# A change to a kernel

A Trainium2 kernel in raw Bass. Each change is traced through the code before it is run; then its result is given, and at the end why.

## The inputs

From the reference program:

~~~python
kernel_name = 'mk_gnn_resnorm_d4_gnn_r32_3aa79d'
~~~

The reference program's inputs, by name, type and shape:

~~~text
x: float32 [3125, 64]
src: int32 [103125]
dst: int32 [103125]
edge_type_8: int32 [103125]
L0_gnn_rel_weight: float32 [8, 4, 64, 64]
L0_gnn_attn_vec: float32 [8, 4, 64]
L0_gnn_rel_emb: float32 [8, 64]
L1_gnn_W: float32 [64, 64]
L1_gnn_b: float32 [64]
L2_gnn_weight: float32 [64, 64]
L2_gnn_bias: float32 [64]
~~~

## The kernel

This version passes the check below. Parts that the changes do not touch are left out, as marked.

~~~python
from contextlib import ExitStack
import concourse.bass as bass
from concourse import mybir
P = 128
F32 = mybir.dt.float32
F16 = mybir.dt.float16
BF16 = mybir.dt.bfloat16
I32 = mybir.dt.int32
ALU = mybir.AluOpType
ACT = mybir.ActivationFunctionType
X = mybir.AxisListType.X
N, D = 3125, 64
E = 103125
R, H = 8, 4
NT = -(-N // P)
# ... lines 16 to 18 left out
PAIR = 2 * P
PAIR_ROWS = 408
EP = PAIR_ROWS * PAIR
WIN = 8
WINS = -(-N // WIN)
BLOCKS = EP // P
PI, PC = 108, 4
ITEMS = PI * PC
COLS = 2 * ITEMS
CI, CC = 100, 12
CITEMS = CI * CC
assert ITEMS >= -(-E // PAIR) + NT - 1 and ITEMS - (NT - 1) < PAIR_ROWS + 1
assert CITEMS >= -(-E // P) + WINS - 1 and CITEMS - 1 - (WINS - 1) < BLOCKS
NODE = D + 1 + R * H
HEAD = D + 2
MSG = H * HEAD
OUTC = MSG + 1
# ... lines 36 to 39 left out
def wait(eng, sem, value):
    eng.wait_ge(sem, value)
    eng.nop(nofuse=True)
def chain(eng, sem, start=0):
    count = [start]
    def step(ins):
        count[0] += 1
        ins.then_inc(sem, 1)
        eng.wait_ge(sem, count[0])
        return ins
    return step
class Scope:
# ... lines 52 to 57 left out
    def sb(self, name, shape, dt=F32):
        return self.ctx.enter_context(self.nc.sbuf_tensor(f"{self.name}_{name}", shape, dt))
    def ps(self, name, shape, dt=F32):
        return self.ctx.enter_context(self.nc.psum_tensor(f"{self.name}_{name}", shape, dt))
    def sem(self, name):
        return self.ctx.enter_context(self.nc.semaphore(f"{self.name}_{name}"))
    def block(self):
        return self.ctx.enter_context(self.nc.Block())
def atanh_ratio_vector(v, eng, n2, t, w1, w2, out, n2_ready, norm_ready, ratio_ready, log_ready, k):
    v(eng.tensor_scalar(n2, n2, 1e-20, None, ALU.max))
    eng.sem_inc(n2_ready, 1)
# ... lines 69 to 74 left out
    eng.sem_inc(ratio_ready, 1)
# ... lines 76 to 92 left out
def layer_norm_vector(v, eng, x, sq, st, var_ready, root_ready, k):
    mean, var = st[:, 0, :], st[:, 1, :]
    bc = lambda a: a.unsqueeze(2).to_broadcast([P, NT, D])
# ... lines 96 to 101 left out
    eng.sem_inc(var_ready, 1)
# ... lines 103 to 108 left out
def constants(nc, g):
    with Scope(nc, "const") as s:
        filled, made = s.sem("filled"), s.sem("made")
        block = s.block()
        @block.gpsimd
        def _(pool):
# ... lines 115 to 118 left out
            pool.iota(g.count[:], [[1, P]], base=0, channel_multiplier=0,
                      allow_small_or_imprecise_dtypes=True).then_inc(made, 1)
            pool.iota(g.count_b[:], [[1, 2 * P]], base=0, channel_multiplier=0,
# ... lines 122 to 128 left out
def stage_edges(nc, g, src, dst, et):
    with Scope(nc, "stage") as s:
        pad_dst, pad_zero = s.sb("pad_dst", [1, EP - E], I32), s.sb("pad_zero", [1, EP - E], I32)
        filled, stored, x_cleared = s.sem("filled"), s.sem("stored"), s.sem("x_cleared")
# ... lines 133 to 150 left out
def walk(nc, g, s, name, row_len, lanes, cols, tile, tiles, unit):
    last_rows = EP // row_len
    lr, lc = 102, EP // row_len // 102
    last = s.sb(f"{name}_last", [lr, lc], I32)
    lastf = s.sb(f"{name}_lastf", [lr, lc])
    edge = s.sb(f"{name}_edge", [P, tiles - 1])
    below = s.sb(f"{name}_below", [lr, lc, tiles - 1], BF16)
    start = s.sb(f"{name}_start", [P, tiles - 1])
    number = s.sb(f"{name}_number", [lanes, cols])
    past = s.sb(f"{name}_past", [lanes, cols, tiles - 1], BF16)
    tile_of, row_of = s.sb(f"{name}_tile_of", [lanes, cols]), s.sb(f"{name}_row_of", [lanes, cols])
    row_int = s.sb(f"{name}_row_int", [lanes, cols], I32)
    tile_int = s.sb(f"{name}_tile_int", [lanes, cols], I32)
    starts = s.ps(f"{name}_starts", [P, 512])
    with Scope(nc, f"{name}_walk") as w:
        loaded, counted, compared, summed, own = (w.sem(n) for n in ("loaded", "counted", "compared", "summed", "own"))
        block = w.block()
        @block.sync
        def _(sp):
            ends = g.flat_dst.rearrange("(a b n) -> a b n", a=lr, n=row_len)
            sp.dma_start(last[:], ends[:, :, row_len - 1], allow_slow_non_contiguous=True).then_inc(loaded, 16)
        @block.gpsimd
        def _(pool):
            pool.iota(edge[:], [[tile, tiles - 1]], base=tile, channel_multiplier=0,
                      allow_small_or_imprecise_dtypes=True).then_inc(counted, 1)
            pool.iota(number[:], [[lanes, cols]], base=0, channel_multiplier=1,
                      allow_small_or_imprecise_dtypes=True).then_inc(counted, 1)
        @block.tensor
        def _(pe):
            pe.wait_ge(compared, 1)
            for c in range(lc):
                m = pe.matmul(starts[:, 0:tiles - 1], g.ones_b[0:lr, :], below[:, c, :], start=(c == 0), stop=(c == lc - 1))
            m.then_inc(summed, 1)
        @block.vector
        def _(dve):
            v = chain(dve, own)
            v(dve.memset(g.ones_b[:], 1.0))
            dve.wait_ge(loaded, 16)
            dve.wait_ge(counted, 2)
            v(dve.tensor_copy(lastf[:], last[:]))
            v(dve.tensor_tensor(below[:], lastf[:].unsqueeze(2).to_broadcast([lr, lc, tiles - 1]),
                                edge[0:lr, :].unsqueeze(1).to_broadcast([lr, lc, tiles - 1]), ALU.is_lt))
            dve.sem_inc(compared, 1)
            v(dve.tensor_scalar(start[:], edge[:], 1.0 / tile, None, ALU.mult))
            dve.wait_ge(summed, 1)
            v(dve.tensor_tensor(start[:], start[:], starts[:, 0:tiles - 1], ALU.add))
            v(dve.tensor_tensor(past[:], number[:].unsqueeze(2).to_broadcast([lanes, cols, tiles - 1]),
                                start[0:lanes, :].unsqueeze(1).to_broadcast([lanes, cols, tiles - 1]), ALU.is_ge))
# ... lines 199 to 203 left out
def gather_rows(nc, g, name, flats, outs, row_int, lanes, cols, row_len, tile_int, tile_dram):
    with Scope(nc, f"{name}_rows") as w:
        landed, stored = w.sem("landed"), w.sem("stored")
        block = w.block()
        @block.gpsimd
        def _(pool):
            for flat, out in zip(flats, outs):
                for c in range(cols):
                    pool.indirect_dma_start(
                        out=out[:, c, :], out_offset=None, in_=flat.rearrange("(r n) -> r n", n=row_len),
                        in_offset=bass.IndirectOffsetOnAxis(ap=row_int[:, c:c + 1], axis=0)).then_inc(landed, 16)
            pool.wait_ge(landed, 16 * len(flats) * cols)
        @block.sync
        def _(sp):
            sp.dma_start(tile_dram[0:lanes * cols].rearrange("(c p) -> p c", p=lanes), tile_int[:],
                         allow_slow_non_contiguous=True).then_inc(stored, 16)
            sp.wait_ge(stored, 16)
def items_layer0(nc, g):
    with Scope(nc, "it0") as s:
        tile_of, tile_int, row_int = walk(nc, g, s, "it0", PAIR, PI, PC, P, NT, 1.0)
        rows = [s.sb(n, [PI, PC, PAIR], I32) for n in ("src", "dst", "et")]
        gather_rows(nc, g, "it0", (g.flat_src, g.flat_dst, g.flat_et), rows, row_int, PI, PC, PAIR, tile_int, g.tile0_dram)
        srcf, dstf, etf, lane, key, w = (s.sb(n, [PI, PC, PAIR]) for n in ("srcf", "dstf", "etf", "lane", "key", "w"))
        guard = s.sb("guard", [1, 2])
        turned = [s.ps(f"turned{k}", [P, PC, P]) for k in range(2)]
        with Scope(nc, "it0b") as q:
            own, ready, turn, copied, stored = (q.sem(n) for n in ("own", "ready", "turn", "copied", "stored"))
            block = q.block()
            jobs = [(srcf, g.src_col), (etf, g.msg_col), (lane, g.lane_col), (w, g.et_col)]
            @block.vector
            def _(dve):
                v = chain(dve, own)
                v(dve.memset(guard[:], -1.0))
                v(dve.memset(g.lane_col[:, COLS:], -1.0))
# ... lines 238 to 240 left out
                for c in range(PC):
                    v(dve.tensor_scalar(key[:, c, 0:1], tile_of[:, c:c + 1], float(P), None, ALU.mult))
                    v(dve.tensor_scalar(lane[:, c, :], dstf[:, c, :], key[:, c, 0:1], None, ALU.subtract))
                v(dve.tensor_scalar(key[:], lane[:], 0.0, None, ALU.is_ge))
                v(dve.scalar_tensor_tensor(key[:], lane[:], float(P), key[:], ALU.is_lt, ALU.mult))
                v(dve.scalar_tensor_tensor(key[:], dstf[:], 1.0, key[:], ALU.add, ALU.mult))
                dve.sem_inc(ready, 1)
                n = 0
                for _, col in jobs:
                    for k in range(2):
                        n += 1
                        dve.wait_ge(turn, n)
                        dve.tensor_copy(col[:, 0:COLS].rearrange("p (c i k) -> p c i k", c=PC, k=2)[:, :, :, k],
                                        turned[k][:, :, 0:PI]).then_inc(copied, 1)
                dve.wait_ge(copied, n)
            @block.tensor
            def _(pe):
                pe.wait_ge(ready, 1)
                n = 0
                for arr, _ in jobs:
                    for k in range(2):
                        if n >= 2:
                            pe.wait_ge(copied, n - 1)
# ... lines 264 to 268 left out
            def _(sp):
                sp.wait_ge(ready, 1)
                sp.dma_start(g.key_dram[1:1 + ITEMS * PAIR].rearrange("(c p n) -> p c n", c=PC, n=PAIR), key[:]).then_inc(stored, 16)
                ends = g.key_dram[0:2 + ITEMS * PAIR].rearrange("(a n) -> a n", a=1)
                sp.dma_start(ends[:, 0:1], guard[:, 0:1]).then_inc(stored, 16)
                sp.dma_start(ends[:, 1 + ITEMS * PAIR:2 + ITEMS * PAIR], guard[:, 1:2]).then_inc(stored, 16)
                sp.wait_ge(stored, 48)
def node_table(nc, g, attn_vec, xT, factor):
    with Scope(nc, "node") as s:
# ... lines 278 to 282 left out
        loaded, own, turn, turned, dots, table, stored, n2_ready, norm_ready, ratio_ready, log_ready = (
            s.sem(n) for n in ("loaded", "own", "turn", "turned", "dots", "table", "stored", "n2_ready", "norm_ready",
# ... lines 285 to 289 left out
        def _(sp):
            sp.dma_start(av[:], attn_vec.rearrange("r h d -> (r h) d")).then_inc(loaded, 16)
# ... lines 292 to 295 left out
        def _(pe):
            pe.wait_ge(loaded, 16)
# ... lines 298 to 313 left out
        def _(dve):
            v = chain(dve, own)
# ... lines 316 to 324 left out
            v(dve.tensor_copy(g.node[:, :, D:D + 1], n2[:].unsqueeze(2)))
# ... lines 326 to 330 left out
            dve.sem_inc(table, 1)
            atanh_ratio_vector(v, dve, n2[:], t[:], w1[:], w2[:], factor[:], n2_ready, norm_ready, ratio_ready, log_ready, 1)
def message_table(nc, g, rel_weight, xT, factor):
    with Scope(nc, "msg") as s:
# ... lines 335 to 337 left out
        row = s.sb("row", [P, 2, R * H, HEAD])
        pm = [s.ps(f"pm{k}", [P, R * H, D]) for k in range(2)]
        loaded, own, product, squared, m2_ready, root, tanh_done, row_ready = (
            s.sem(n) for n in ("loaded", "own", "product", "squared", "m2_ready", "root", "tanh_done", "row_ready"))
        row_stored = [s.sem(f"row_stored{b}") for b in range(2)]
        block = s.block()
        @block.sync
        def _(sp):
            sp.dma_start(w[:], rel_weight.rearrange("r h i o -> i r h o")).then_inc(loaded, 16)
# ... lines 347 to 354 left out
        def _(pe):
            pe.wait_ge(loaded, 16)
# ... lines 357 to 376 left out
        def _(dve):
            v = chain(dve, own)
            v(dve.memset(row[:, :, :, D + 1:HEAD], 1.0))
            for i in range(NT):
# ... lines 381 to 386 left out
                dve.sem_inc(m2_ready, 1)
# ... lines 388 to 398 left out
                v(dve.tensor_copy(row[:, b, :, D:D + 1], lam[:, b].unsqueeze(2)))
                v(dve.tensor_tensor(row[:, b, :, 0:D], pm[b][:], coef[:, b].unsqueeze(2).to_broadcast([P, R * H, D]), ALU.mult))
                dve.sem_inc(row_ready, 1)
def edge_products(nc, g, a):
    with Scope(nc, "prod") as s:
        idx = s.sb("idx", [P, 2, 4], I32)
        xs = s.sb("xs", [P, 2, 4, NODE])
        oh = s.sb("oh", [P, 2, 4, P], BF16)
# ... lines 407 to 412 left out
        landed = [s.sem(f"landed{k}") for k in range(2)]
        idx_ready, slot_free, oh_ready, turn, ohT_ready, xd_ready, sq_taken, own = (
            s.sem(n) for n in ("idx_ready", "slot_free", "oh_ready", "turn", "ohT_ready", "xd_ready", "sq_taken", "own"))
        primed = s.sem("primed")
        tiles = s.sb("tiles", [1, ITEMS], I32)
        block = s.block()
        STEPS = COLS // 4
        OWN = 8
        @block.sync
        def _(sp):
            sp.dma_start(tiles[:], g.tile0_dram[0:ITEMS].rearrange("(a n) -> a n", a=1)).then_inc(primed, 16)
            sp.wait_ge(primed, 16)
        @block.gpsimd
        def _(pool):
            with pool.Fori(0, STEPS // 2) as turn_of_two:
                it = turn_of_two * 2
                for k in range(2):
                    wait(pool, slot_free, it + k + 1)
                    pool.tensor_copy(idx[:, k, :], g.src_col[:, bass.ds((it + k) * 4, 4)]).then_inc(idx_ready, 1)
                    wait(pool, idx_ready, it + k + 1)
                    for j in range(4):
                        pool.indirect_dma_start(
                            out=xs[:, k, j, :], out_offset=None, in_=g.node_dram[:, :],
                            in_offset=bass.IndirectOffsetOnAxis(ap=idx[:, k, j:j + 1], axis=0)).then_inc(landed[k], 16)
        @block.tensor
        def _(pe):
            pe.wait_ge(primed, 16)
            with pe.Fori(0, STEPS // 2) as turn_of_two:
                it = turn_of_two * 2
                for k in range(2):
                    wait(pe, oh_ready, it + k + 1)
                    for j in range(4):
                        m = pe.transpose(turned[k][:, j, :], oh[:, k, j, :], g.ident_b[:])
                    m.then_inc(turn, 1)
                    wait(pe, ohT_ready, it + k + 1)
                    for j in range(2):
                        tile = pe.value_load(tiles[0:1, bass.ds((it + k) * 2 + j, 1)], min_val=0, max_val=NT - 1)
                        for h in range(2):
                            m = pe.matmul(xd[k][:, 2 * j + h, 0:NODE], ohT[:, k, 2 * j + h, :],
                                          g.node[:, bass.ds(tile, 1), :].rearrange("p a d -> p (a d)"), start=True, stop=True)
                    m.then_inc(xd_ready, 1)
        @block.scalar
        def _(act):
            with act.Fori(0, STEPS // 2) as turn_of_two:
                it = turn_of_two * 2
                for k in range(2):
                    wait(act, turn, it + k + 1)
                    act.copy(ohT[:, k], turned[k][:]).then_inc(ohT_ready, 1)
                    wait(act, landed[k], it * 32 + 64)
                    act.copy(a.s2[:, bass.ds((it + k) * 4, 4)], xs[:, k, :, D]).then_inc(sq_taken, 1)
        @block.vector
        def _(dve):
            def one_hot(slot, cols):
                dve.tensor_tensor(oh[:, slot], g.count[:].unsqueeze(1).to_broadcast([P, 4, P]),
                                  g.lane_col[:, cols].unsqueeze(2).to_broadcast([P, 4, P]), ALU.is_equal).then_inc(oh_ready, 1)
            dve.sem_inc(slot_free, 2)
            one_hot(0, slice(0, 4))
            with dve.Fori(0, STEPS // 2) as turn_of_two:
                it = turn_of_two * 2
                for k in range(2):
                    base = (it + k) * OWN
                    cols = bass.ds((it + k) * 4, 4)
                    one_hot(1 - k, bass.ds((it + k) * 4 + 4, 4))
                    dve.tensor_tensor(rel[:, k], g.count[:, 0:R].unsqueeze(1).to_broadcast([P, 4, R]),
                                      g.et_col[:, cols].unsqueeze(2).to_broadcast([P, 4, R]), ALU.is_equal).then_inc(own, 1)
                    wait(dve, landed[k], it * 32 + 64)
                    wait(dve, own, base + 1)
                    picked = rel[:, k].unsqueeze(3).to_broadcast([P, 4, R, H])
# ... lines 481 to 483 left out
                    wait(dve, own, base + 2)
                    dve.tensor_reduce(a.ps[:, cols, :], ws[:, k].rearrange("p j (r h) -> p j h r", r=R), X,
                                      ALU.add).then_inc(own, 1)
                    wait(dve, xd_ready, it + k + 1)
# ... lines 488 to 491 left out
                    wait(dve, own, base + 4)
                    dve.tensor_reduce(a.gram[:, cols], prod[:, k], X, ALU.add).then_inc(own, 1)
                    wait(dve, own, base + 5)
                    dve.tensor_reduce(a.pd[:, cols, :], wd[:, k].rearrange("p j (r h) -> p j h r", r=R), X,
                                      ALU.add).then_inc(own, 1)
                    dve.tensor_copy(a.d2[:, cols], xd[k][:, :, D]).then_inc(own, 1)
                    wait(dve, sq_taken, it + k + 1)
                    wait(dve, own, base + 8)
                    dve.sem_inc(slot_free, 1)
def edge_weights(nc, g, a):
    with Scope(nc, "wts") as s:
        w0, w1, w2, w3 = (s.sb(n, [P, COLS]) for n in ("w0", "w1", "w2", "w3"))
        own, n2_ready, norm_ready, ratio_ready, log_ready = (
            s.sem(n) for n in ("own", "n2_ready", "norm_ready", "ratio_ready", "log_ready"))
# ... lines 506 to 511 left out
        def _(dve):
            v = chain(dve, own)
# ... lines 514 to 522 left out
            v(dve.tensor_tensor(a.ps[:], a.ps[:], w0[:].unsqueeze(2).to_broadcast([P, COLS, H]), ALU.mult))
            v(dve.tensor_tensor(a.pd[:], a.pd[:], w1[:].unsqueeze(2).to_broadcast([P, COLS, H]), ALU.mult))
# ... lines 525 to 534 left out
            v(dve.tensor_tensor(a.ps[:], a.ps[:], w3[:].unsqueeze(2).to_broadcast([P, COLS, H]), ALU.mult))
# ... lines 536 to 538 left out
    with Scope(nc, "scan") as s:
# ... lines 540 to 548 left out
        loaded, turn, taken, own, ends_ready, endsT, carry_ready, carried, ex_ready, back, backed = (
            s.sem(n) for n in ("loaded", "turn", "taken", "own", "ends_ready", "endsT", "carry_ready", "carried",
# ... lines 551 to 553 left out
        def _(sp):
            for d, k in enumerate((kp, kc, kn)):
                sp.dma_start(k[:], g.key_dram[d:d + PI * SEQ].rearrange("(q n) -> q n", n=SEQ)).then_inc(loaded, 16)
# ... lines 557 to 591 left out
        def _(dve):
            v = chain(dve, own)
# ... lines 594 to 600 left out
            dve.wait_ge(loaded, 48)
# ... lines 602 to 605 left out
            v(dve.memset(carry[:], BIG))
            for d, (brk, src, out) in enumerate(((kp, sc, fwd), (kn, fwd, bwd))):
                flip = (lambda t: t) if d == 0 else (lambda t: t[:, ::-1])
                last = SEQ - 1 if d == 0 else 0
                for h in range(H):
                    v(dve.tensor_tensor_scan(flip(out[:, h, :]), flip(brk[:]), flip(src[:, h, :]), BIG, ALU.add, ALU.max))
                v(dve.tensor_copy(ends[:, 2 * d, :], out[:, :, last]))
                v(dve.tensor_reduce(ends[:, 2 * d + 1, 0:1], brk[:], X, ALU.min))
                v(dve.tensor_copy(ends[:, 2 * d + 1, 1:H], ends[:, 2 * d + 1, 0:1].to_broadcast([PI, H - 1])))
                dve.sem_inc(ends_ready, 1)
                dve.wait_ge(endsT, d + 1)
                v(dve.tensor_copy(chainT[:, 2 * d:2 * d + 2, :], pe_ends[0:H, 0:2 * P].rearrange("p (b n) -> p b n", b=2)[:, :, 0:PI]))
                to = carry[:, 0, 1:PI + 1] if d == 0 else carry[:, 1, 0:PI]
                v(dve.tensor_tensor_scan(flip(to), flip(chainT[:, 2 * d + 1, :]), flip(chainT[:, 2 * d, :]), BIG, ALU.add, ALU.max))
                dve.sem_inc(carry_ready, 1)
                dve.wait_ge(carried, d + 1)
                v(dve.tensor_copy(cin[:, d, :], pe_ends[0:PI, 256:256 + H]))
                for h in range(H):
                    v(dve.tensor_tensor_scan(flip(out[:, h, :]), flip(brk[:]), flip(src[:, h, :]), cin[:, d, h:h + 1], ALU.add, ALU.max))
            v(dve.tensor_tensor(sc[:], sc[:], bwd[:], ALU.subtract))
            dve.sem_inc(carry_ready, 1)
            n = 0
            for h in range(H):
                for q in range(0, 8, 4):
                    dve.wait_ge(back, n + 1)
                    out = g.ex[:].rearrange("p (q m) h -> p m q h", m=8)[:, q:q + 4, :, h]
                    dve.tensor_copy(out, turned[n % 2][:, :, 0:PI]).then_inc(backed, 1)
                    n += 1
# ... lines 634 to 650 stand in the diff
            sp.dma_start(tiles[:, 2:], g.tile0_dram[0:ITEMS].rearrange("(a n) -> a n", a=1)).then_inc(primed, 16)
# ... lines 652 to 673 stand in the diff
                                          start=(h == 0), stop=(h == 1))
# ... lines 675 to 711 stand in the diff
        sq = s.sb("sq", [P, NT, D])
        sq4 = s.sb("sq4", [P, NT, D])
        h_new = s.sb("h_new", [P, NT, D])
        inv, den, coef, n2, t, w1, w2, f = (s.sb(n, [P, NT, H]) for n in ("inv", "den", "coef", "n2", "t", "w1", "w2", "f"))
        a2, nrm, th = (s.sb(n, [P, NT]) for n in ("a2", "nrm", "th"))
        st = s.sb("st", [P, 2, NT])
        own, n2_ready, norm_ready, ratio_ready, log_ready, a2_ready, root, tanh_done, var_ready, root_ready, shrink_ready = (
            s.sem(n) for n in ("own", "n2_ready", "norm_ready", "ratio_ready", "log_ready", "a2_ready", "root",
                               "tanh_done", "var_ready", "root_ready", "shrink_ready"))
        block = s.block()
        heads = g.sums[:, :, 0:MSG].rearrange("p t (h c) -> p t h c", h=H)
        @block.scalar
        def _(act):
            atanh_ratio_scalar(act, n2[:], t[:], w1[:], n2_ready, norm_ready, ratio_ready, log_ready, 1)
            act.wait_ge(n2_ready, 2)
            act.activation(w1[:], n2[:], ACT.Sqrt).then_inc(shrink_ready, 1)
            act.wait_ge(a2_ready, 1)
            act.activation(nrm[:], a2[:], ACT.Sqrt).then_inc(root, 1)
            act.wait_ge(root, 1)
            act.activation(th[:], nrm[:], ACT.Tanh, scale=0.1).then_inc(tanh_done, 1)
            layer_norm_scalar(act, st, var_ready, root_ready, 1)
        @block.vector
        def _(dve):
            v = chain(dve, own)
            v(dve.tensor_scalar(inv[:], heads[:, :, :, D + 1], 0.5, None, ALU.max))
            v(dve.reciprocal(inv[:], inv[:]))
            v(dve.tensor_tensor(den[:], heads[:, :, :, D], inv[:], ALU.mult))
            v(dve.tensor_scalar(den[:], den[:], 1e-06, None, ALU.add))
            v(dve.reciprocal(coef[:], den[:]))
            v(dve.tensor_tensor(coef[:], coef[:], inv[:], ALU.mult))
            for h in range(H):
                v(dve.tensor_tensor(sq[:], heads[:, :, h, 0:D], coef[:, :, h:h + 1].to_broadcast([P, NT, D]), ALU.mult))
# ... lines 744 to 747 left out
            dve.sem_inc(n2_ready, 1)
# ... lines 749 to 752 left out
            bc = lambda a, h: a[:, :, h:h + 1].to_broadcast([P, NT, D])
            v(dve.tensor_tensor(h_new[:], heads[:, :, 0, 0:D], bc(coef, 0), ALU.mult))
            for h in range(1, H):
                v(dve.tensor_tensor(sq[:], heads[:, :, h, 0:D], bc(coef, h), ALU.mult))
                v(dve.tensor_tensor(h_new[:], h_new[:], sq[:], ALU.add))
            v(dve.tensor_tensor(sq[:], h_new[:], h_new[:], ALU.mult))
            v(dve.tensor_reduce(a2[:], sq[:], X, ALU.add))
            v(dve.tensor_scalar(a2[:], a2[:], 1e-20, None, ALU.max))
            dve.sem_inc(a2_ready, 1)
            dve.wait_ge(tanh_done, 1)
            v(dve.reciprocal(a2[:], nrm[:]))
            v(dve.scalar_tensor_tensor(a2[:], a2[:], 10.0, th[:], ALU.mult, ALU.mult))
            v(dve.tensor_tensor(h_new[:], h_new[:], a2[:].unsqueeze(2).to_broadcast([P, NT, D]), ALU.mult))
            v(dve.tensor_tensor(g.x[:], g.x[:], h_new[:], ALU.add))
            v(dve.tensor_copy(g.deg_in[:], g.sums[:, :, MSG]))
            layer_norm_vector(v, dve, g.x[:], sq[:], st, var_ready, root_ready, 1)
def items_matrix(nc, g):
    if True:
        lo_col, cell_col, tiles = g.lo_col, g.cell_col, g.tiles1
        with Scope(nc, "cmi") as q:
            tile_of, tile_int, row_int = walk(nc, g, q, "cmi", P, CI, CC, WIN, WINS, float(WIN))
            rows = [q.sb(n, [CI, CC, P], I32) for n in ("src", "dst")]
            lane_of, tile_src = q.sb("lane_of", [CI, CC, P], I32), q.sb("tile_src", [CI, CC, P], I32)
            gather_rows(nc, g, "cmi", (g.flat_src, g.flat_dst), rows, row_int, CI, CC, P, tile_int, g.tile1_dram)
            lof, hif, win, inside = (q.sb(n, [CI, CC, P]) for n in ("lof", "hif", "win", "inside"))
            turned = [q.ps(f"turned{k}", [P, 4, P]) for k in range(2)]
            own, ready, turn, copied, loaded, zeroed = (q.sem(n) for n in ("own", "ready", "turn", "copied", "loaded", "zeroed"))
            block = q.block()
# ... lines 781 to 792 stand in the diff
                v(dve.tensor_copy(hif[:], tile_src[:]))
                v(dve.tensor_scalar(tile_of[:], tile_of[:], float(WIN), None, ALU.mult))
                v(dve.tensor_copy(win[:], rows[1][:]))
                v(dve.tensor_tensor(win[:], win[:], tile_of[:].unsqueeze(2).to_broadcast([CI, CC, P]), ALU.subtract))
                v(dve.scalar_tensor_tensor(hif[:], hif[:], float(WIN), win[:], ALU.mult, ALU.add))
                v(dve.tensor_scalar(inside[:], win[:], 0.0, None, ALU.is_ge))
                v(dve.scalar_tensor_tensor(inside[:], win[:], float(WIN), inside[:], ALU.is_lt, ALU.mult))
                v(dve.scalar_tensor_tensor(hif[:], hif[:], 1.0, inside[:], ALU.add, ALU.mult))
                v(dve.tensor_scalar(hif[:], hif[:], -1.0, None, ALU.add))
                dve.sem_inc(ready, 1)
                n = 0
                for _, col in jobs:
                    for c in range(0, CC, 4):
                        n += 1
                        dve.wait_ge(turn, n)
                        dve.tensor_copy(col[:, c * CI:(c + 4) * CI].rearrange("p (c i) -> p c i", c=4),
                                        turned[(n - 1) % 2][:, :, 0:CI]).then_inc(copied, 1)
                dve.wait_ge(copied, n)
            @block.tensor
            def _(pe):
                pe.wait_ge(ready, 1)
                n = 0
                for arr, _ in jobs:
                    for c in range(0, CC, 4):
                        if n >= 2:
                            pe.wait_ge(copied, n - 1)
                        for j in range(4):
                            m = pe.transpose(turned[n % 2][:, j, 0:CI], arr[:, c + j, :], g.ident[0:CI, 0:CI])
                        m.then_inc(turn, 1)
                        n += 1
def count_matrix(nc, g):
    with Scope(nc, "cmb") as s:
        S = 4
        CELLS = NT * WIN
        lane = s.sb("lane", [P, 2, S, P], BF16)
        cell = s.sb("cell", [P, 2, S, CELLS], BF16)
        cell_now, lane_now = s.sb("cell_now", [P, 2 * S]), s.sb("lane_now", [P, 2 * S])
        lanes_ready = s.sem("lanes_ready")
        got = s.sb("got", [P, 2, S, CELLS], F16)
        part = [s.ps(f"part{k}", [P, 2, 512]) for k in range(4)]
        own, cleared, lane_ready, cell_ready, part_ready, part_taken, got_added, copied = (
            s.sem(n) for n in ("own", "cleared", "lane_ready", "cell_ready", "part_ready", "part_taken", "got_added", "copied"))
        zeroed = s.sem("zeroed")
        block = s.block()
        ROUNDS = CITEMS // (2 * S)
        @block.gpsimd
        def _(pool):
            for i in range(NT // 2, NT):
                m = pool.memset(g.matrix[:, i, :].bitcast(F32), 0.0)
            m.then_inc(zeroed, 1)
        @block.tensor
        def _(pe):
            pe.sem_inc(part_ready, 2)
            with pe.Fori(0, ROUNDS) as r:
                for k in range(2):
                    wait(pe, cell_ready, r * 2 + k + 1)
                    wait(pe, part_taken, r * 2 + k + 1)
                    for j in range(S):
                        m = pe.matmul(part[2 * k + j // 2][:, j % 2, 0:CELLS], lane[:, k, j, :], cell[:, k, j, :],
                                      start=True, stop=True)
                    m.then_inc(part_ready, 1)
# ... lines 854 to 868 stand in the diff
            for i in range(NT // 2):
# ... lines 870 to 892 stand in the diff
                dve.tensor_copy(lane_now[:], g.lo_col[:, bass.ds(r * 2 * S, 2 * S)]).then_inc(own, 1)
# ... lines 894 to 906 stand in the diff
        own, ready, root, summed = s.sem("own"), s.sem("ready"), s.sem("root"), s.sem("summed")
        junk = s.sb("junk", [P, NP], F16)
        block = s.block()
        BY_VECTOR = 13
        @block.scalar
        def _(act):
            for i in range(BY_VECTOR, NT):
                act.activation(junk[:], g.matrix[:, i, :], ACT.Copy, accum_out=deg[:, 0, i:i + 1]).then_inc(summed, 1)
                act.wait_ge(summed, i + 1 - BY_VECTOR)
            act.wait_ge(ready, 1)
            act.activation(r[:], m[:], ACT.Sqrt).then_inc(root, 1)
        @block.vector
        def _(dve):
            v = chain(dve, own)
            v(dve.tensor_reduce(deg[:, 0, 0:BY_VECTOR], g.matrix[:, 0:BY_VECTOR, :], X, ALU.add))
            dve.wait_ge(summed, NT - BY_VECTOR)
            v(dve.tensor_copy(deg[:, 1, :], g.deg_in[:]))
            v(dve.tensor_scalar(m[:], deg[:], 1.0, None, ALU.max))
            dve.sem_inc(ready, 1)
            v(dve.reciprocal(g.per_deg[:], m[:]))
            dve.wait_ge(root, 1)
            v(dve.reciprocal(m[:], r[:]))
            v(dve.scalar_tensor_tensor(g.root_deg[:], deg[:], 0.0, m[:], ALU.is_gt, ALU.mult))
def graph_layer(nc, g, name, pre, reverse, scale_in, scale_out, w_dram, b_dram, relu, out=None):
    with Scope(nc, name) as s:
        has_w = w_dram is not None
        w = s.sb("w", [D, D])
        bias = s.sb("bias", [P, D])
# ... lines 935 to 944 left out
        loaded, own, ready, turn, turned, multiplied, parts_ready, summed, taken, flipped, var_ready, root_ready, stored = (
            s.sem(n) for n in ("loaded", "own", "ready", "turn", "turned", "multiplied", "parts_ready", "summed", "taken",
                               "flipped", "var_ready", "root_ready", "stored"))
        flip_turn = s.sem("flip_turn")
        block = s.block()
        bc = lambda a: a.unsqueeze(2).to_broadcast([P, NT, D])
# ... lines 951 to 953 left out
        def _(sp):
            if has_w:
                sp.dma_start(w[:], w_dram[:, :]).then_inc(loaded, 16)
                sp.dma_start(bias[:], b_dram.rearrange("(a n) -> a n", a=1).to_broadcast([P, D])).then_inc(loaded, 16)
                sp.wait_ge(loaded, 32)
            if out is not None:
                sp.wait_ge(stored, 1)
                sp.dma_start(out[0:FULL * P, :].rearrange("(t p) d -> p t d", p=P), g.x[:, 0:FULL, :]).then_inc(loaded, 16)
                sp.dma_start(out[FULL * P:N, :], g.x[0:REST, FULL, :]).then_inc(loaded, 16)
                sp.wait_ge(loaded, 32)
# ... lines 964 to 974 left out
        def times_w_tensor(pe, src):
            pe.wait_ge(loaded, 32)
# ... lines 977 to 997 left out
        def _(pe):
# ... lines 999 to 1002 left out
            if not reverse:
                for j in range(NT):
                    if j >= 2:
                        pe.wait_ge(taken, j - 1)
                    for i in range(NT):
                        m = pe.matmul(pc[j % 2][:, 0:3 * D], g.matrix[:, i, j * P:(j + 1) * P],
                                      parts[:, i].rearrange("p a d -> p (a d)"), start=(i == 0), stop=(i == NT - 1))
                    m.then_inc(summed, 1)
            else:
                steps = [(i, q) for i in range(NT) for q in jgroups]
                def turn_group(n):
# ... lines 1014 to 1016 left out
                    for j in range(q, min(q + 8, NT)):
                        m = pe.transpose(pt[n % 2][:, j - q, :], g.matrix[:, i, j * P:(j + 1) * P], g.ident_h[:])
# ... lines 1019 to 1034 left out
        def _(dve):
            v = chain(dve, own)
            if pre:
                dve.sem_inc(ready, 1)
# ... lines 1039 to 1046 left out
            dve.sem_inc(parts_ready, 1)
# ... lines 1048 to 1052 left out
            if has_w and not pre:
                dve.sem_inc(ready, 1)
                times_w_vector(dve, agg)
            if has_w:
                v(dve.tensor_tensor(agg[:], agg[:], bias[:].unsqueeze(1).to_broadcast([P, NT, D]), ALU.add))
# ... lines 1058 to 1061 left out
            if out is not None:
                dve.sem_inc(stored, 1)
class Shared:
    pass
def build(nc, x, src, dst, edge_type_8, rel_weight, attn_vec, rel_emb, W1, b1, W2, b2, out):
# ... lines 1067 to 1069 left out
    g.flat_src, g.flat_dst, g.flat_et = (dram(n, [EP], I32) for n in ("flat_src", "flat_dst", "flat_et"))
    g.key_dram = dram("keys", [ITEMS * PAIR + 2])
    g.node_dram = dram("node_table", [NP, NODE])
    g.msg_dram = dram("message_table", [NP * R, MSG])
    g.tile0_dram, g.tile1_dram = dram("tiles0", [ITEMS], I32), dram("tiles1", [CITEMS], I32)
    with Scope(nc, "g") as s:
        g.ident, g.ident_b, g.ident_h = s.sb("ident", [P, P]), s.sb("ident_b", [P, P], BF16), s.sb("ident_h", [P, P], F16)
        g.count, g.ones, g.ones_b = s.sb("count", [P, P]), s.sb("ones", [P, 1]), s.sb("ones_b", [P, P], BF16)
        g.count_b = s.sb("count_b", [P, 2 * P], BF16)
        g.x = s.sb("x", [P, NT, D])
        g.deg_in = s.sb("deg_in", [P, NT])
        g.per_deg, g.root_deg = s.sb("per_deg", [P, 2, NT]), s.sb("root_deg", [P, 2, NT])
        constants(nc, g)
        stage_edges(nc, g, src, dst, edge_type_8)
        with Scope(nc, "l0") as l0:
            g.src_col, g.msg_col = (l0.sb(n, [P, COLS], I32) for n in ("src_col", "msg_col"))
            g.lane_col, g.et_col = l0.sb("lane_col", [P, COLS + 4]), l0.sb("et_col", [P, COLS])
            items_layer0(nc, g)
            g.ex = l0.sb("ex", [P, COLS, H])
            with Scope(nc, "l0n") as n0:
                g.node = n0.sb("node", [P, NT, NODE])
                with Scope(nc, "l0t") as t0:
                    xT, factor = t0.sb("xT", [D, NT, P]), t0.sb("factor", [P, NT])
                    node_table(nc, g, attn_vec, xT, factor)
                    message_table(nc, g, rel_weight, xT, factor)
                with Scope(nc, "l0a") as a0:
                    a = Shared()
                    a.s2, a.d2, a.gram = (a0.sb(n, [P, COLS]) for n in ("s2", "d2", "gram"))
                    a.ps, a.pd = a0.sb("ps", [P, COLS, H]), a0.sb("pd", [P, COLS, H])
                    edge_products(nc, g, a)
                    edge_weights(nc, g, a)
            g.sums = l0.sb("sums", [P, NT, OUTC])
            edge_sums(nc, g)
# ... lines 1103 to 1109 stand in the diff
            out_degrees(nc, g)
            deg_out, deg_in = 0, 1
            graph_layer(nc, g, "conv1", True, False, g.root_deg[:, deg_out], g.root_deg[:, deg_in], W1, b1, False)
            graph_layer(nc, g, "conv2", False, True, g.root_deg[:, deg_out], g.root_deg[:, deg_out], W2, b2, True)
            graph_layer(nc, g, "mean3", False, False, g.per_deg[:, deg_out], g.per_deg[:, deg_in], None, None, False, out)
_INS = ["x", "src", "dst", "edge_type_8", "L0_gnn_rel_weight", "L0_gnn_attn_vec", "L0_gnn_rel_emb", "L1_gnn_W",
        "L1_gnn_b", "L2_gnn_weight", "L2_gnn_bias"]
def kernel(**inputs):
    import numpy as _np
    import concourse.bacc as _bacc
    from concourse import mybir as _mybir
    from concourse.bass_utils import run_bass_kernel_spmd as _run
    nc = _bacc.Bacc("TRN2", target_bir_lowering=False, num_devices=1)
    arrays, args = {}, []
    for name in _INS:
        a = _np.ascontiguousarray(inputs[name])
        arrays[f"in_{name}"] = a
        args.append(nc.dram_tensor(f"in_{name}", a.shape, _mybir.dt.from_np(a.dtype), kind="ExternalInput").ap())
    args.append(nc.dram_tensor("out_0", (N, D), F32, kind="ExternalOutput").ap())
    build(nc, *args)
    r = _run(nc, [arrays], core_ids=[0])
    return r.results[0]["out_0"]
~~~

## The check

Each version is built for the chip and then run in the instruction-level simulator with its race detector on. The run must end, and the outputs must be finite and agree with the reference within bounds. A version can fail by a data race, a semaphore race, a deadlock, NaN or inf, wrong values, a read of memory that it has not written, or a refusal by the build. The simulator fills memory that was never written with NaN and refuses most reads of bytes that still belong to an earlier tile. The race detector takes semaphore waits and drains, with what follows from them, as order. Queue order serves between TensorE's matmuls and transposes, except in the row-tile case below; on another engine it does not order a compute instruction's write after an earlier compute instruction's read, whatever the distance. It also counts as data races, when nothing orders them, two engines on one PSUM bank and 32-partition quadrant, reads included; two matmuls from different row tiles of one tiling mode into one bank and quadrant; and two Pool instructions in which different Q7 cores both read or both write the same 16 partitions, the cores being counted from each operand's start partition. A wait on an engine's compute instruction covers its earlier compute instructions. Most reads of SBUF or PSUM bytes last written under another tensor's name are refused, padding included.

## Change 1, to the kernel above

~~~diff
--- before.py
+++ after.py
@@ -634,17 +634,19 @@
             dve.wait_ge(backed, n)
 def edge_sums(nc, g):
     with Scope(nc, "sums") as s:
-        idx = s.sb("idx", [P, 2, 4], I32)
-        msg = s.sb("msg", [P, 2, 4, MSG])
-        val = s.sb("val", [P, 2, 4, OUTC])
-        oh = s.sb("oh", [P, 2, 4, P])
+        S = 4
+        SLOTS = 4
+        STEPS = COLS // S
+        idx = s.sb("idx", [P, SLOTS, S], I32)
+        msg = s.sb("msg", [P, SLOTS, S, MSG])
+        val = s.sb("val", [P, 2, S, OUTC])
+        oh = s.sb("oh", [P, 2, S, P])
         part = [s.ps(f"part{k}", [P, 2, 512]) for k in range(2)]
         tiles = s.sb("tiles", [1, ITEMS + 2], I32)
-        landed = [s.sem(f"landed{k}") for k in range(2)]
-        idx_ready, slot_free, val_ready, part_ready, part_added, primed, own, cleared = (
-            s.sem(n) for n in ("idx_ready", "slot_free", "val_ready", "part_ready", "part_added", "primed", "own", "cleared"))
+        landed = [s.sem(f"landed{k}") for k in range(SLOTS)]
+        idx_ready, slot_free, val_ready, part_ready, primed, own, cleared = (
+            s.sem(n) for n in ("idx_ready", "slot_free", "val_ready", "part_ready", "primed", "own", "cleared"))
         block = s.block()
-        STEPS = COLS // 4
         @block.sync
         def _(sp):
             sp.wait_ge(cleared, 1)
@@ -652,22 +654,20 @@
             sp.wait_ge(primed, 16)
         @block.gpsimd
         def _(pool):
-            with pool.Fori(0, STEPS // 2) as turn_of_two:
-                it = turn_of_two * 2
-                for k in range(2):
-                    wait(pool, slot_free, it + k + 1)
-                    pool.tensor_copy(idx[:, k, :], g.msg_col[:, bass.ds((it + k) * 4, 4)]).then_inc(idx_ready, 1)
-                    wait(pool, idx_ready, it + k + 1)
-                    for j in range(4):
+            with pool.Fori(0, STEPS // SLOTS) as r:
+                for k in range(SLOTS):
+                    wait(pool, slot_free, r * SLOTS + k + 1)
+                    pool.tensor_copy(idx[:, k, :], g.msg_col[:, bass.ds((r * SLOTS + k) * S, S)]).then_inc(idx_ready, 1)
+                    wait(pool, idx_ready, r * SLOTS + k + 1)
+                    for j in range(S):
                         pool.indirect_dma_start(
                             out=msg[:, k, j, :], out_offset=None, in_=g.msg_dram[:, :],
                             in_offset=bass.IndirectOffsetOnAxis(ap=idx[:, k, j:j + 1], axis=0)).then_inc(landed[k], 16)
         @block.tensor
         def _(pe):
-            with pe.Fori(0, STEPS // 2) as turn_of_two:
-                it = turn_of_two * 2
+            with pe.Fori(0, STEPS // 2) as r:
                 for k in range(2):
-                    wait(pe, val_ready, it + k + 1)
+                    wait(pe, val_ready, r * 2 + k + 1)
                     for j in range(2):
                         for h in range(2):
                             m = pe.matmul(part[k][:, j, 0:OUTC], oh[:, k, 2 * j + h, :], val[:, k, 2 * j + h, :],
@@ -675,37 +675,46 @@
                     m.then_inc(part_ready, 1)
         @block.vector
         def _(dve):
-            v = chain(dve, own)
+            def tiles_of(items):
+                return nc.values_load_multi_w_load_instructions(
+                    tiles[0:1, items], engines=[mybir.EngineType.DVE], min_val=0, max_val=NT - 1,
+                    skip_runtime_bounds_check_because="an item's tile is a count of NT - 1 comparisons")[1]
+            def add(part, at, j):
+                to = g.sums[:, bass.ds(at[j], 1), :].rearrange("p a c -> p (a c)")
+                dve.tensor_tensor(to, to, part[:, j, 0:OUTC], ALU.add).then_inc(own, 1)
             dve.memset(tiles[:, 0:2], 0).then_inc(cleared, 1)
-            v(dve.memset(g.sums[:], 0.0))
-            v(dve.memset(val[:, :, :, MSG:OUTC], 1.0))
+            dve.memset(g.sums[:], 0.0)
+            dve.memset(val[:, :, :, MSG:OUTC], 1.0)
+            dve.memset(part[1][:], 0.0).then_inc(cleared, 1)
+            dve.wait_ge(cleared, 2)
             dve.wait_ge(primed, 16)
-            v(dve.memset(part[1][:], 0.0))
-            dve.sem_inc(slot_free, 2)
+            dve.sem_inc(slot_free, SLOTS)
             dve.sem_inc(part_ready, 1)
-            def add(part, tiles_at, n):
-                for j in range(2):
-                    tile = dve.value_load(tiles[0:1, tiles_at(j)], min_val=0, max_val=NT - 1)
-                    at = g.sums[:, bass.ds(tile, 1), :].rearrange("p a c -> p (a c)")
-                    dve.tensor_tensor(at, at, part[:, j, 0:OUTC], ALU.add).then_inc(part_added, 1)
-                    wait(dve, part_added, n + j)
-            with dve.Fori(0, STEPS // 2) as turn_of_two:
-                it = turn_of_two * 2
-                for k in range(2):
-                    cols = bass.ds((it + k) * 4, 4)
-                    dve.tensor_tensor(oh[:, k], g.count[:].unsqueeze(1).to_broadcast([P, 4, P]),
-                                      g.lane_col[:, cols].unsqueeze(2).to_broadcast([P, 4, P]), ALU.is_equal).then_inc(own, 1)
-                    wait(dve, landed[k], it * 32 + 64)
-                    dve.tensor_tensor(val[:, k, :, 0:MSG].rearrange("p j (h c) -> p j h c", h=H),
+            with dve.Fori(0, STEPS // SLOTS) as r:
+                at = tiles_of(bass.ds(r * 2 * SLOTS, 2 * SLOTS))
+                for k in range(SLOTS):
+                    step = r * SLOTS + k
+                    cols = bass.ds(step * S, S)
+                    h = k % 2
+                    dve.tensor_tensor(oh[:, h], g.count[:].unsqueeze(1).to_broadcast([P, S, P]),
+                                      g.lane_col[:, cols].unsqueeze(2).to_broadcast([P, S, P]), ALU.is_equal).then_inc(own, 1)
+                    wait(dve, landed[k], r * (S * 16) + S * 16)
+                    dve.tensor_tensor(val[:, h, :, 0:MSG].rearrange("p j (h c) -> p j h c", h=H),
                                       msg[:, k].rearrange("p j (h c) -> p j h c", h=H),
-                                      g.ex[:, cols, :].unsqueeze(3).to_broadcast([P, 4, H, HEAD]), ALU.mult).then_inc(own, 1)
-                    wait(dve, own, (it + k) * 2 + 5)
+                                      g.ex[:, cols, :].unsqueeze(3).to_broadcast([P, S, H, HEAD]), ALU.mult).then_inc(own, 1)
+                    dve.wait_ge(own, 4 * k + 2)
                     dve.sem_inc(val_ready, 1)
                     dve.sem_inc(slot_free, 1)
-                    wait(dve, part_ready, it + k + 1)
-                    add(part[1 - k], lambda j: bass.ds((it + k) * 2 + j, 1), (it + k) * 2 + 1)
+                    wait(dve, part_ready, step + 1)
+                    for j in range(2):
+                        add(part[1 - h], at[2 * k:2 * k + 2], j)
+                        dve.wait_ge(own, 4 * k + 2 + j + 1)
+                dve.sem_clear(own)
             dve.wait_ge(part_ready, STEPS + 1)
-            add(part[1], lambda j: slice(ITEMS + j, ITEMS + j + 1), 2 * STEPS + 1)
+            at = tiles_of(slice(ITEMS, ITEMS + 2))
+            for j in range(2):
+                add(part[1], at, j)
+                dve.wait_ge(own, j + 1)
 def finish_layer0(nc, g):
     with Scope(nc, "fin0") as s:
         TH = NT * H
@@ -781,12 +790,12 @@
             jobs = [(lof, lo_col), (hif, cell_col)]
             @block.sync
             def _(sp):
-                sp.dma_start(tiles[:, 4:], g.tile1_dram[0:CITEMS].rearrange("(a n) -> a n", a=1)).then_inc(loaded, 16)
+                sp.dma_start(tiles[:, 8:], g.tile1_dram[0:CITEMS].rearrange("(a n) -> a n", a=1)).then_inc(loaded, 16)
                 sp.wait_ge(loaded, 16)
             @block.vector
             def _(dve):
                 v = chain(dve, own)
-                v(dve.memset(tiles[:, 0:4], 0))
+                v(dve.memset(tiles[:, 0:8], 0))
                 v(dve.tensor_scalar(lane_of[:], rows[0][:], P - 1, None, ALU.bitwise_and))
                 v(dve.tensor_copy(lof[:], lane_of[:]))
                 v(dve.tensor_scalar(tile_src[:], rows[0][:], 7, None, ALU.logical_shift_right))
@@ -854,15 +863,14 @@
         @block.scalar
         def _(act):
             act.sem_inc(part_taken, 2)
-            act.sem_inc(copied, 1)
-            act.sem_inc(got_added, 1)
+            act.sem_inc(copied, 2)
             with act.Fori(0, ROUNDS) as r:
                 for k in range(2):
                     wait(act, part_ready, r * 2 + k + 3)
                     wait(act, got_added, r * 2 + k + 1)
                     act.copy(got[:, k, 0:2, :], part[2 * k][:, :, 0:CELLS])
                     act.copy(got[:, k, 2:4, :], part[2 * k + 1][:, :, 0:CELLS]).then_inc(copied, 1)
-                    wait(act, copied, r * 2 + k + 2)
+                    wait(act, copied, r * 2 + k + 3)
                     act.sem_inc(part_taken, 1)
         @block.vector
         def _(dve):
@@ -870,23 +878,18 @@
                 m = dve.memset(g.matrix[:, i, :].bitcast(F32), 0.0)
             m.then_inc(zeroed, 1)
             dve.wait_ge(zeroed, 2)
-            def one_hots(k):
-                for j in range(S):
-                    n = k * S + j
-                    dve.tensor_scalar(lane[:, k, j, :], g.count_b[:, 0:P], lane_now[:, n:n + 1], None, ALU.is_equal)
-                    m = dve.tensor_scalar(cell[:, k, j, :], g.count_b[:, 0:CELLS], cell_now[:, n:n + 1], None, ALU.is_equal)
-                m.then_inc(cell_ready, 1)
-            def add(k, at, done):
-                for j in range(S):
-                    to = g.matrix[:, :, bass.ds(at[j], WIN)]
-                    dve.tensor_tensor(to, to, got[:, k, j, :].rearrange("p (a b) -> p a b", b=WIN), ALU.add).then_inc(own, 1)
-                    dve.wait_ge(own, done + j + 1)
-                dve.sem_inc(got_added, 1)
-            def windows(first):
+            def one_hots(k, j):
+                n = k * S + j
+                dve.tensor_scalar(lane[:, k, j, :], g.count_b[:, 0:P], lane_now[:, n:n + 1], None, ALU.is_equal)
+                return dve.tensor_scalar(cell[:, k, j, :], g.count_b[:, 0:CELLS], cell_now[:, n:n + 1], None, ALU.is_equal)
+            def add(k, j, at):
+                to = g.matrix[:, :, bass.ds(at, WIN)]
+                dve.tensor_tensor(to, to, got[:, k, j, :].rearrange("p (a b) -> p a b", b=WIN), ALU.add).then_inc(own, 1)
+            def windows(items):
                 return nc.values_load_multi_w_load_instructions(
-                    g.tiles1[0:1, first], engines=[mybir.EngineType.DVE], min_val=0, max_val=(WINS - 1) * WIN,
+                    g.tiles1[0:1, items], engines=[mybir.EngineType.DVE], min_val=0, max_val=(WINS - 1) * WIN,
                     skip_runtime_bounds_check_because="a window's start is a count of rows' ends, at most WINS - 1, times WIN")[1]
-            dve.memset(got[:, 1].rearrange("p a b -> p (a b)"), 0.0).then_inc(zeroed, 1)
+            dve.memset(got[:].rearrange("p k a b -> p (k a b)"), 0.0).then_inc(zeroed, 1)
             dve.wait_ge(zeroed, 3)
             with dve.Fori(0, ROUNDS) as r:
                 dve.tensor_copy(cell_now[:], g.cell_col[:, bass.ds(r * 2 * S, 2 * S)]).then_inc(own, 1)
@@ -894,13 +897,22 @@
                 at = windows(bass.ds(r * 2 * S, 2 * S))
                 dve.wait_ge(own, 2)
                 for k in range(2):
-                    wait(dve, part_ready, r * 2 + k + 1)
-                    one_hots(k)
                     wait(dve, copied, r * 2 + k + 1)
-                    add(1 - k, at[k * S:(k + 1) * S], 2 + k * S)
+                    for j in range(S):
+                        add(k, j, at[k * S + j])
+                        m = one_hots(k, j)
+                        if j < S - 1:
+                            dve.wait_ge(own, 2 + k * (S + 1) + j + 1)
+                    m.then_inc(own, 1)
+                    dve.wait_ge(own, 2 + (k + 1) * (S + 1))
+                    dve.sem_inc(cell_ready, 1)
+                    dve.sem_inc(got_added, 1)
                 dve.sem_clear(own)
-            dve.wait_ge(copied, 2 * ROUNDS + 1)
-            add(1, windows(slice(CITEMS, CITEMS + S)), 0)
+            dve.wait_ge(copied, 2 * ROUNDS + 2)
+            at = windows(slice(CITEMS, CITEMS + 2 * S))
+            for n in range(2 * S):
+                add(n // S, n % S, at[n])
+                dve.wait_ge(own, n + 1)
 def out_degrees(nc, g):
     with Scope(nc, "deg") as s:
         deg, m, r = s.sb("deg", [P, 2, NT]), s.sb("m", [P, 2, NT]), s.sb("r", [P, 2, NT])
@@ -1103,7 +1115,7 @@
             finish_layer0(nc, g)
         with Scope(nc, "m") as m:
             g.lo_col, g.cell_col = (m.sb(n, [P, CITEMS]) for n in ("lo_col", "cell_col"))
-            g.tiles1 = m.sb("tiles1", [1, CITEMS + 4], I32)
+            g.tiles1 = m.sb("tiles1", [1, CITEMS + 8], I32)
             items_matrix(nc, g)
             g.matrix = m.sb("matrix", [P, NT, NP], F16)
             count_matrix(nc, g)
~~~

### Trace

1. Hunks in order.
 - `edge_sums` allocation: `idx` and `msg` go from 2 to 4 slots. `val` and `oh` keep 2. `landed` becomes four semaphores, and `part_added` goes.
 - `edge_sums` pool and PE: the pool loop runs 4 slots per trip. The PE loop is only renamed.
 - `edge_sums` vector: eight tile numbers are loaded per trip, `own` is cleared each trip, and the setup memsets are unchained.
 - `items_matrix`: the lead of `tiles1` goes from 4 to 8 zeros.
 - `count_matrix` scalar: `copied` starts at 2, and the starting increment of `got_added` is removed.
 - `count_matrix` vector: adds and one-hots interleave, `got` lags two steps, and the tail adds 8 items.
 - `build`: `tiles1` becomes `[1, CITEMS + 8]`.

2. Loop counts. ITEMS = 432, COLS = 864 and STEPS = 216. The pool and DVE loops run 54 trips of 4, and PE runs 108 trips of 2, so all make 216 steps. Space in `edge_sums`: `msg` is 4·4·264·4 = 16,896 bytes, 8,448 more. With `sums` 26,500, `ex` 13,824 and the rest, the printed tensors there come to about 95 KB, far from the limit. PSUM is still 2 × 2 banks.

3. Gather slots. For step n the pool needs `slot_free` ≥ n+1. DVE gives 4 at the start and 1 per finished step. Steps 0 to 3 start at once. Step 4 needs 5, so step 0 must have passed `dve.wait_ge(own, 4 * k + 2)`, which covers its read of `msg[:, 0]`. Step 215 needs 216 = 4 + 212, so steps 0 to 211 are finished. Can `idx[:, k]` be overwritten while a DMA still reads it? The same `slot_free` follows DVE's wait on `landed[k]` at its full 64 per trip, so those DMAs have completed. At r = 0, 27 and 53 the waits are for 64, 1792 and 3456, which is 64(r+1). The next trip's DMAs on that semaphore cannot start before the current wait has passed, so partial increments never mix.

4. `own` in `edge_sums`. For k = 0: `oh` gives 1, `val` 2, wait 2; the adds give 3 and 4, with waits 3 and 4. For k = 3 the base is 12: wait 14, then 15 and 16. Then comes `dve.sem_clear(own)`. Is an increment outstanding at the clear? The value is 16 and all 16 have been waited for. Only DVE touches `own`. After trip 53 the tail starts from 0 and waits for 1 and 2, correctly.

5. Reuse of `oh`, `val` and `part`. At step n DVE waits for `part_ready` ≥ n+1, which is 1 from DVE plus n from PE, so matmuls 0 to n−1 are complete. It then adds `part[1 - h]`, written by step n−1. Step 0 adds the zeroed `part[1]`. Before writing `oh[:, h]` at step n, the previous step's wait proved matmuls through n−2 complete, the last readers of that half. PE may be writing `part[h]` during the add, but each `part` is `[P, 2, 512]` fp32, two whole banks, so the banks differ. Matmul n+1 into `part[1 - h]` needs `val_ready` = n+2, posted after both adds of step n were waited for. Two adds to one tile are separated by their own wait.

6. Setup. `memset(g.sums)` and `memset(val...)` carry no increment. Does anything order them before use? `part[1]`'s memset raises `cleared` to 2 on the same engine after them, and `dve.wait_ge(cleared, 2)` covers the earlier instructions. SP's wait for `cleared` ≥ 1 can be met first only by the `tiles[:, 0:2]` memset, since DVE is in order. The DMA writes `tiles[:, 2:]`, and `primed` is awaited before any load. `part_ready`'s starting 1 precedes any PE increment, because PE needs `val_ready`.

7. Tile numbers. Step n uses `tiles[8r + 2k + j]` = `tiles[2n + j]`, which is item 2(n−1)+j and matches the delayed `part`. At r = 53 the load ends at 432. The tail reads 432 and 433 of 434 entries. The eight-value load has the same form as the existing one in `count_matrix`; register pressure cannot be totalled from the page, but no line shows an excess.

8. `tiles1`: memset 0:8, DMA 8:1208 with 1200 entries, so they are disjoint and fill it. Growth is 16 bytes, and the printed tensors of `count_matrix` add to about 192 KB with a 160,000-byte matrix. Its last read is 1200:1208, in bounds. Both parts are written under the name `tiles1`.

9. `count_matrix` between engines, n = 2r+k, 300 steps. DVE waits for `copied` ≥ n+1. ACT starts at 2 and adds one per step, so this proves the copy of step n−2 done. Does removing DVE's wait on `part_ready` expose `lane[k]` and `cell[k]`? ACT copied step n−2 after `part_ready` ≥ n+1, that is PE's 2 plus n−1 steps, so PE's reads in step n−2 are finished and the order follows through `copied`. ACT writes `got[:, k]` at step n after `got_added` ≥ n+1, and DVE posts this after adding the old content. PE needs `part_taken` ≥ n+1, which is 2 plus copies through n−2; this is unchanged. ACT's own wait is n+3 = 2 + (n+1), exact.

10. Deadlock? At n = 0 DVE passes on the starting `copied`, adds zeros, and posts `cell_ready` 1 and `got_added` 1. PE and ACT then run step 0 and `copied` becomes 3. DVE's n = 1 needs 2, and n = 2 needs 3. The cycle advances through n = 299, and `copied` ends at 302, the tail's `2 * ROUNDS + 2`.

11. `own` in `count_matrix`. The two column copies give 2. For k = 0 the adds give 3, 4, 5 with matching waits, the fourth add gives 6, the last one-hot 7, and the wait is `2 + (k + 1) * (S + 1)` = 7. For k = 1: 8, 9, 10, 11, 12, and the wait is 12. So no two matrix adds overlap. All one-hot reads of `lane_now` and `cell_now` finish before the next trip rewrites them. The clear meets no outstanding increment.

12. Values. Round r's windows are items 8(r−1)+4k+j, which match `got[:, k, j]` of step n−2. Round 0 uses window 0 with both halves of `got` zeroed; the memset raises `zeroed` to 3, which is awaited. The tail adds both halves, k = n // 4 and j = n % 4, with items 1192 to 1199. Each item is added exactly once. Operands stay in SBUF with the same dtypes as before.

13. Weighing: no fault was found. The riskiest access is the rewrite of `lane`/`cell` without a direct `part_ready` wait; `wait(dve, copied, r * 2 + k + 1)` closes it. What remains is the unseen builder's handling of the new multi-value loads. The version is expected to pass.

Verdict before the run: it passes the check (chance of passing: 91 in 100).

### Result

The version passed the check.

## Why change 1 passed

A near version failed with a data race:

~~~text
RaceCondition: Single-core race (core 0)
WRITE(cmb_cell_now) without proper synchronization with prior op READ(cmb_cell_now) which is DVE instruction #3431, but this WRITE is only synchronized with DVE instructions through #3429.
Prior Instruction I-3369 : DVE TensorScalarPtr out=[dt.bfloat16@cmb_cell_set+1400:[[1600, 128], [1, 200]]] in=[dt.bfloat16@g_count_b_set:[[256, 128], [1, 200]], dt.float32@cmb_cell_now_set+7:[[8, 128], [1, 1]]] op0=AluOpType.is_equal reverse0=False op1=AluOpType.bypass reverse1=False apply_transpose=False is_tensor_scalar_addr=False is_scalar_tensor_tensor=False is_tensor_tensor_scan=False negate_second_output=False  update:S[cmb_cell_ready]++1
[cut]
~~~

From that version to this one:

~~~diff
--- before.py
+++ after.py
@@ -903,7 +903,8 @@
                         m = one_hots(k, j)
                         if j < S - 1:
-                            dve.wait_ge(own, 2 + k * S + j + 1)
-                    m.then_inc(cell_ready, 1)
-                    dve.wait_ge(own, 2 + k * S + S)
+                            dve.wait_ge(own, 2 + k * (S + 1) + j + 1)
+                    m.then_inc(own, 1)
+                    dve.wait_ge(own, 2 + (k + 1) * (S + 1))
+                    dve.sem_inc(cell_ready, 1)
                     dve.sem_inc(got_added, 1)
                 dve.sem_clear(own)
~~~

`count_matrix` could most easily have broken at the turn of its loop. Each trip begins with `dve.tensor_copy(cell_now[:], ...)`, a write over bytes that the previous trip's one-hots read as pointer scalars. The check's stated rule is that DVE queue order does not order a write after an earlier read, while a wait covers the instruction waited for and those before it.

The near version put the last one-hot's increment on `cell_ready`, and its final wait, `dve.wait_ge(own, 2 + k * S + S)`, reached 10 at k = 1. That counts two copies and eight adds, so it covers only the fourth add. Two instructions follow that add: the lane one-hot and the cell one-hot. The message fits: the unordered read is #3431, at `cell_now` element 7 (k = 1, j = 3), and order reaches #3429, likely that add.

Here `m.then_inc(own, 1)` marks the last cell one-hot. The counts are 7 at k = 0 and 12 at k = 1, exactly what `dve.wait_ge(own, 2 + (k + 1) * (S + 1))` demands. The reads are therefore complete before `sem_clear(own)` and the next copy. `dve.sem_inc(cell_ready, 1)` comes after that wait, so PE still sees finished one-hots.

On a chip. No chip run of this version is shown, and a pass in the simulator leaves that open.

The trace in hindsight. The forecast was right. Step 11 decided it: it counts 7 and 12 with the last one-hot included, and states that the reads of `lane_now` and `cell_now` finish before the next trip rewrites them. The near run confirms that this wait is the one that matters. Step 13 ranks the rewrite of `lane`/`cell` as the riskiest access; that order is sound through `copied`, but the near failure was on `cell_now`. The pass settles step 7's doubt about registers and step 13's about the builder's multi-value loads; both had rested on unseen builder behaviour.

To carry over. When one-hots and adds are interleaved on DVE and an increment moves between semaphores, check that a wait or an explicit drain ahead of each overwrite covers the last reader of every buffer that the next trip overwrites, not merely the last add.
